# A change to a kernel

A Trainium2 kernel in raw Bass. Each change is traced through the code before it is run; then its result is given, and at the end why.

## The inputs

From the reference program:

~~~python
kernel_name = 'mk_flamingo_gated_d4_seqx_r4_e1ae16'
~~~

The reference program's inputs, by name, type and shape:

~~~text
x: float32 [8, 256, 256]
ctx_1024: float32 [8, 77, 256]
mask_BxS2_bf1: bool [8, 77]
g_xattn: float32 [4]
g_ffn: float32 [4]
L0_xattn_fm_w: float32 [16, 16]
L0_xattn_fm_b: float32 [16]
L0_xattn_fc_w: float32 [256, 512]
L0_xattn_fc_b: float32 [256]
L0_ffn_weight: float32 [256, 256]
L1_xattn_Wq: float32 [256, 256]
L1_xattn_bq: float32 [256]
L1_xattn_Wk: float32 [256, 256]
L1_xattn_bk: float32 [256]
L1_xattn_Wv: float32 [256, 256]
L1_xattn_bv: float32 [256]
L1_ffn_W1: float32 [1024, 256]
L1_ffn_b1: float32 [1024]
L1_ffn_W2: float32 [256, 1024]
L1_ffn_b2: float32 [256]
L2_xattn_wq_w: float32 [256, 256]
L2_xattn_wq_b: float32 [256]
L2_xattn_wk_w: float32 [256, 256]
L2_xattn_wk_b: float32 [256]
L2_xattn_wv_w: float32 [256, 256]
L2_xattn_wv_b: float32 [256]
L2_xattn_wo_w: float32 [256, 256]
L2_xattn_wo_b: float32 [256]
L2_ffn_router_w: float32 [8, 256]
L2_ffn_w1: float32 [8, 256, 1024]
L2_ffn_w2: float32 [8, 1024, 256]
L3_xattn_W1: float32 [256, 256]
L3_xattn_b1: float32 [256]
L3_xattn_W2: float32 [256, 256]
L3_xattn_b2: float32 [256]
L3_xattn_gamma: float32 [256]
L3_xattn_beta: float32 [256]
L3_ffn_weights: float32 [256, 256]
L3_ffn_scale: float32 [256]
L3_ffn_bias: float32 [256]
~~~

## The kernel

This version passes the check below. Parts that the changes do not touch are left out, as marked.

~~~python
B, S, D = 8, 256, 256
P = 128
CH = D // P
TT = B * S // P
TB = S // P
KEYS = 77
NK = B * KEYS
HALF = NK // 2
HEADS = 16
HG = 4
GR = HEADS // HG
GK = HG * KEYS
# ... lines 13 to 18 left out
PAIRS = B // 2
ITEMS = 2 * GR
# ... lines 21 to 24 left out
def build(nc, a, out, phases=8):
# ... lines 26 to 34 left out
    with ctx:
# ... lines 36 to 47 left out
            def past(self, n):
                return n + (self.base + 1)
# ... lines 50 to 55 left out
        class Chain:
            def __init__(self, eng, s, base=0):
                self.eng, self.s, self.base, self.n = eng, s, base, 0
            def step(self, ins):
                self.n += 1
                ins.then_inc(self.s.sem, 1)
            def settle(self):
                self.eng.wait_ge(self.s.sem, self.s.past(self.base + self.n))
            def link(self, ins):
                self.step(ins)
                self.settle()
# ... lines 67 to 73 left out
        x = sb("x", [P, TT, D])
        xkeep = sb("xkeep", [P, TT, D])
# ... lines 76 to 145 left out
        cols = sb("cols", [P, 20])
# ... lines 147 to 180 left out
        topv = sb("topv", [P, TT, 2])
        topi = sb("topi", [P, TT, 2])
        lower = sb("lower", [P, P])
        iota = sb("iota", [P, P + 4 * TT + MT])
        rown = sb("rown", [P, MT], i32)
        dest = sb("dest", [P, MT], i32)
        gate2 = sb("gate2", [P, TT, 2])
# ... lines 188 to 193 left out
        got = experts[:, 0:2 * TT * D].rearrange("p (b k t d) -> p b k t d", b=B, k=2, t=TB)
# ... lines 195 to 199 left out
        spots = ptall[:, 0:2 * TT * MT].bitcast(bf16).rearrange("p (q i j) -> p q i j", i=2, j=MT)
        here = ptall[:, 2 * TT * MT:3 * TT * MT].bitcast(bf16).rearrange("p (q j) -> p q j", j=MT)
# ... lines 202 to 208 left out
        xs_d = nc.dram_tensor("expert_in", [TT * P, D], f32).ap()
        yt_d = nc.dram_tensor("token_out", [3 * B * S + MT * P, D], f32).ap()
        L = (0, 3, 4)
        SC = B * GR
# ... lines 213 to 226 left out
        stat = shared("stat", {0: B, 4: TT})
# ... lines 228 to 232 left out
        done = shared("done", {0: B, 3: TT, 4: TT})
        dve = shared("dve", {4: TT})
        prep_p = {n: counted(f"prep_p{n}") for n in (0,)}
        prep_a = {n: counted(f"prep_a{n}") for n in (0, 4)}
        prep_v = {n: counted(f"prep_v{n}") for n in (0, 1, 3, 4)}
# ... lines 238 to 246 left out
        v2_s = sem("v2_s")
        z2_s = sem("z2_s")
# ... lines 249 to 256 left out
        f_p = shared("f_p", {0: B, 4: TT})
# ... lines 258 to 262 left out
        lg_p = counted("lg_p")
# ... lines 264 to 297 left out
        c8, r8, n8, t8, k8, f8, xb7 = gm, gs, gqm, gf, gk, gq2, gbi
        bet7 = sem("bet7")
        d8 = sem("d8")
        g7 = sem("g7")
        xg7 = sem("xg7")
        bt7 = sem("bt7")
        fold7 = sem("fold7")
        w8p = sem("w8p")
        inv_d = sem("inv_d")
        rt_l = counted("rt_l")
        rt_m = counted("rt_m")
        rt_i = counted("rt_i")
        rt_c = counted("rt_c")
        block = ctx.enter_context(nc.Block())
        TERN = 16
        def rows2(b):
            return x[:, TB * b:TB * b + TB, :]
        def late(n):
            return E * EW + n * EW
        N4 = SC
# ... lines 318 to 324 stand in the diff
               for h in (1, 0, 0, 0)]
        def l5_cols(b):
            return bank(3)[:, 320 + TB * E * b:320 + TB * E * (b + 1)] if b < B // 2 else bank(3)[:, 0:TB * E]
        def top_kb(q, p):
            return kb[p] if q else kb_first[p]
        def top_wk(q, p, c):
            return wk[p][:, CH * (q % 2) + c, :] if q else wq[p][:, c, :]
        def flat(v):
            return v.rearrange("p t n -> p (t n)").rearrange("p (j k) -> p j k", k=KEYS)
        @block.sync
        def _(sp):
            xv = a["x"].rearrange("b (t p) d -> p (b t) d", p=P)
            sp.dma_start(ident[:, :], a["ident"]).then_inc(s_ctx, 16)
            sp.dma_start(ctxn[:, :, :], a["ctx"].rearrange("b k d -> k b d")).then_inc(s_ctx, 16)
            for dst, key in ((lower, "lower"), (iota, "iota"), (hsel, "hsel"), (cols, "cols")):
                sp.dma_start(dst[:, :], a[key]).then_inc(s_cst, 16)
            sp.dma_start(graw[:, :], a["g"].partition_broadcast(P)).then_inc(s_cst, 16)
            sp.dma_start(rows, a["rows"].partition_broadcast(KEYS)).then_inc(s_cst, 16)
            sp.dma_start(row0[:, :], a["row0"]).then_inc(s_cst, 16)
            sp.dma_start(fmw[:, :, :], a["fmw"]).then_inc(s_w[0], 16)
# ... lines 345 to 359 left out
            if phases >= 3:
                sp.wait_ge(f_p[0].sem, f_p[0].past(B))
                sp.dma_start(stage2.rearrange("p (c n) -> p c n", c=FF // P),
                             a["bw2"].rearrange("(c p) n -> p c n", p=P)).then_inc(s_bw2, 16)
            if phases >= 6:
# ... lines 365 to 370 left out
                sp.wait_ge(done[3].sem, done[3].past(TT))
                sp.wait_ge(sc_p[4].sem, sc_p[4].past(ITEMS))
# ... lines 373 to 381 left out
                sp.wait_ge(done[4].sem, done[4].past(TT))
# ... lines 383 to 407 left out
        def _(gp):
# ... lines 409 to 482 left out
            for h in range(2):
                nc.gpsimd.memset(pair2[:, :, :, h, :, 16 - 16 * h:32 - 16 * h].rearrange("p b c h e -> p (b c) h e"),
                                 0.0).then_inc(z2_s, 1)
            gp.wait_ge(s_setp.sem, s_setp.past(3))
            if phases >= 4:
# ... lines 488 to 517 left out
                def top_mask(i):
                    b, u = 2 * (i // ITEMS) + i % 2, i % 2
# ... lines 520 to 523 left out
                def top_shift(i):
# ... lines 525 to 529 left out
                    if i + 2 < N4:
                        top_pads(u)
                def top_keys(q, p, c):
                    if q:
                        gp.wait_ge(sc_p[4].sem, sc_p[4].past(ITEMS * q - 5 + 4 * c + p))
                    if q == 1 and c == 0:
                        gp.wait_ge(done[3].sem, done[3].past(TT))
# ... lines 537 to 546 left out
                def top_norm(i):
                    u = i % 2
                    gp.wait_ge(rc_s, i + 1)
                    pv = flat(pr[u])
                    nc.gpsimd.tensor_tensor(pv, pv, rden[u][:, :].unsqueeze(2).broadcast_to([P, TB * HG, KEYS]),
                                            ALU.mult).then_inc(nm_s, 1)
# ... lines 553 to 567 left out
                            gp.wait_ge(prep_a[4].sem, prep_a[4].past(4))
                        for p in range(2):
                            top_keys(0, p, k - 16)
                    if 0 <= k - 2 < B:
                        post_scale(k - 2, 1e-5, mv_a, rs_a, nm_a, acs, an, ar)
                    if 0 <= k - 6 < B:
                        mid_bias(k - 6)
                        mid_scales(k - 6)
                    if 0 <= k - 10 < B:
                        mid_hidden(k - 10, 0)
                gp.wait_ge(prep_v[4].sem, prep_v[4].past(5))
                top_mask(0)
                for k in range(N4 + 2):
                    if 1 <= k < N4 + 1:
                        top_shift(k - 1)
                    if k >= 2:
                        top_norm(k - 2)
                    q, j = k // ITEMS, k % ITEMS
                    if k + 1 < N4:
                        top_mask(k + 1)
# ... lines 588 to 594 stand in the diff
                    if k - 1 in l5_at:
                        l5_scale(l5_at[k - 1])
                    if k == N4:
                        l5_scale(B // 2)
            if phases >= 5:
                for b in range(B // 2 + 1, B):
                    l5_scale(b)
            if phases >= 6:
                gp.wait_ge(inv_h, 1)
                nc.gpsimd.tensor_tensor(spots[:, :, 1, :], here, iota[:, P + 2 * TT:P + 4 * TT].unsqueeze(2)
                                        .broadcast_to([P, 2 * TT, MT]), ALU.mult).then_inc(inv_q, 1)
                gp.wait_ge(s_kd, B * 16)
                gp.wait_ge(keep_s.sem, keep_s.past(B))
                gp.wait_ge(inv_s.sem, inv_s.past(1))
                for j in range(MT + 6):
                    if j < MT:
                        gp.wait_ge(m_xp.sem, m_xp.past(max(j - 2, 0)))
                        gp.indirect_dma_start(xsb[j % 3], None, xs_d,
                                              bass.IndirectOffsetOnAxis(ap=rown[:, j:j + 1], axis=0)
                                              ).then_inc(s_ld[j % 3], 16)
# ... lines 615 to 652 left out
        def _(ac):
# ... lines 654 to 665 left out
            for j in range(2 * GR):
                ac.wait_ge(prep_p[0].sem, prep_p[0].past(j + 1))
                nc.scalar.activation(kall[:, j // 2, (j % 2) * HALF:(j % 2 + 1) * HALF], bank(j)[:, 0:HALF], ACT.Exp,
                                     bias=cols[:, 0:1]).then_inc(prep_a[0].sem, 1)
# ... lines 670 to 686 left out
            def lx_features(b, r):
# ... lines 688 to 691 left out
                nc.scalar.activation(wk[p][:, :, :].rearrange("p (u r) s -> p u r s", r=2)[:, :, r, :],
                                     bank(2 + r).rearrange("p (u s) -> p u s", u=2), ACT.Exp, bias=cols[:, 0:1]
# ... lines 694 to 703 left out
            def lx_out(b, j):
                i = GR * b + j
                ac.wait_ge(pv_p[0].sem, pv_p[0].past(i + 1))
                if b >= 2:
                    ac.wait_ge(f_p[0].sem, f_p[0].past(b - 1))
# ... lines 709 to 765 left out
            def mid_queries(b):
# ... lines 767 to 770 left out
                for m in range(CH):
                    ins = nc.scalar.activation(wq[p][:, m, :], bank(1)[:, m * S:(m + 1) * S], ACT.Identity,
                                               bias=cols[:, 1 + m:2 + m])
# ... lines 774 to 819 left out
            def mid_keys1(j):
                ac.wait_ge(k1p, j + 1)
                nc.scalar.activation(key1[:, j // 2, (j % 2) * HALF:(j % 2 + 1) * HALF], bank(4)[:, 0:HALF],
                                     ACT.Identity, bias=cols[:, 3 + j // 2:4 + j // 2]).then_inc(k1s, 1)
            def mid_keys2(j):
                ac.wait_ge(k2p, j + 1)
                if j == 0:
                    ac.wait_ge(kb_s[0].sem, kb_s[0].past(B))
                nc.scalar.activation(k2[:, j // 2, (j % 2) * HALF:(j % 2 + 1) * HALF], bank(6)[:, 0:HALF],
                                     ACT.Identity, bias=cols[:, 7 + j // 2:8 + j // 2]).then_inc(prep_a[4].sem, 1)
            if phases >= 4:
                def top_norm(q, p):
                    ac.wait_ge(rstd[4].sem, rstd[4].past(2 * q + p + 1))
                    if q:
                        ac.wait_ge(xtp[4].sem, xtp[4].past(2 * q - 1 + p))
                    else:
                        ac.wait_ge(ft, B)
                    for t in range(TB):
                        ins = nc.scalar.activation(xn[p][:, t, :], x[:, 4 * q + 2 * p + t, :], ACT.Identity,
                                                   bias=nm_l[p][:, t:t + 1], scale=rs_l[p][:, t, :])
                    ins.then_inc(nrm[4].sem, 1)
                def l5_norm(b):
# ... lines 842 to 848 stand in the diff
                    if b >= 2:
                        ac.wait_ge(lg_p.sem, lg_p.past(b - 1))
                    copy(xnT[b % 2][:, :, :].rearrange("p c s -> p (c s)"), bank(2)).then_inc(xts[5].sem, 1)
                def l5_turned_half(b, k):
                    ac.wait_ge(xtp[5].sem, xtp[5].past(b + 1))
                    ac.wait_ge(pv_p[4].sem, pv_p[4].past(k - 2))
                    if b:
                        ac.wait_ge(lg_p.sem, lg_p.past(b))
                    for t in range(TB):
                        ins = copy(xT5[b][:, t, :, :].rearrange("p c s -> p (c s)"), bank(6 + t)[:, S:2 * S])
                    ins.then_inc(xts[5].sem, 1)
                def top_turned(q, sides=range(2)):
                    for p in sides:
                        ac.wait_ge(xtp[4].sem, xtp[4].past(2 * q + p + 1))
                        if q:
                            ac.wait_ge(q_p[4].sem, q_p[4].past(2 * q - 1 + p))
                        else:
                            ac.wait_ge(fm, B)
                        copy(xnT[p][:, :, :].rearrange("p c s -> p (c s)"), bank((4 if q else 2) + p)).then_inc(xts[4].sem, 1)
                def top_queries(q, p):
# ... lines 869 to 871 left out
                    elif q == 1:
                        ac.wait_ge(done[3].sem, done[3].past(TT))
                    elif q == 3 and p == 0:
                        ac.wait_ge(lg_p.sem, lg_p.past(1))
                    for m in range(CH):
                        src = bank((4 if q else 2) + p)[:, m * S:(m + 1) * S]
                        nc.scalar.activation(top_wk(q, p, m), src, ACT.Identity,
                                             bias=cols[:, 12 + m:13 + m], scale=-0.25).then_inc(q_s[4].sem, 1)
                def top_scores(i):
                    u = i % 2
                    ac.wait_ge(sc_p[4].sem, sc_p[4].past(i + 1))
                    if i < 2:
                        ac.wait_ge(ad, B)
                    if i >= 2:
                        ac.wait_ge(s_ab.sem, s_ab.past(i - 1))
                    nc.scalar.activation(topv8[u][:, :, 0:KEYS].rearrange("p (t h) k -> p t h k", t=TB),
                                         ps[u][:, :, 0:GK].rearrange("p t (h k) -> p t h k", h=HG),
                                         ACT.Copy).then_inc(sc_r[4].sem, 1)
                def top_abs(i):
                    u = i % 2
                    ac.wait_ge(sc_d.sem, sc_d.past(i + 1))
                    if i == 0:
                        ac.wait_ge(go, TT)
                    if i >= 2:
                        ac.wait_ge(pt_p[4].sem, pt_p[4].past(i - 1))
                    nc.scalar.activation(flat(pr[u]), topv8[u][:, :, 0:KEYS], ACT.Abs).then_inc(s_ab.sem, 1)
# ... lines 898 to 903 stand in the diff
                            ac.wait_ge(nm_s, i - 1)
                    for j in range(4 * half, 4 * half + 4):
                        row = flat(pr[u])[:, j, :]
                        ins = nc.scalar.activation(row, row, ACT.Exp, scale=mcol[:, b:b + 1], accum_out=ssum[u][:, j:j + 1])
                    if half:
                        ins.then_inc(ex_s[4].sem, 1)
                def top_turned_probs(i):
                    ac.wait_ge(pt_p[4].sem, pt_p[4].past(i + 1))
                    if i >= 2:
                        ac.wait_ge(pv_p[4].sem, pv_p[4].past(i - 1))
                    nc.scalar.activation(pt[i % 2][:, :].rearrange("p (u n) -> p u n", u=2), ps[2][0:KEYS, :, :],
                                         ACT.Copy).then_inc(pt_s[4].sem, 1)
                def top_out(i):
                    q, j, u = i // ITEMS, i % ITEMS, i % 2
                    ac.wait_ge(pv_p[4].sem, pv_p[4].past(i + 1))
                    if q >= 2:
                        ac.wait_ge(f_p[4].sem, f_p[4].past(4 * (q - 1)))
                    copy(oT[u][:, CH * (q % 2) + j // 4, :], bank(6 + u)[:, 0:S]).then_inc(oc_s, 1)
                for k in range(B + 12):
                    if k < 4:
# ... lines 924 to 940 left out
                    if 0 <= k - 6 < B:
                        mid_norm_g(k - 6)
                    if 0 <= k - 11 < B:
                        mid_magic(k - 11, 1)
                    if 0 <= k - 4 < B:
                        mid_exp(k - 4)
                    if 0 <= k - 10 < B:
                        mid_gelu(k - 10, 0)
                    if 0 <= k - 9 < B:
                        mid_turned_g(k - 9)
                    if 0 <= k - 2 < B:
                        mid_norm_a(k - 2)
                    if 0 <= k - 4 < B:
                        mid_probs(k - 4)
                    if 0 <= k - 11 < B:
                        mid_hidden_t(k - 11, 0)
                    if 0 <= k - 10 < B:
                        mid_gelu(k - 10, 1)
                    if k in (14, 15):
                        top_norm(0, k - 14)
# ... lines 961 to 967 stand in the diff
                        top_queries(0, 1)
                for k in range(N4 + 3):
                    if 1 <= k < N4 + 1:
                        top_abs(k - 1)
                    q, j = (k - 1) // ITEMS + 1, (k - 1) % ITEMS
                    if k >= 3 and (k - 3) // 2 % 2:
                        top_out(k - 3)
                    if k + 1 < N4:
                        top_scores(k + 1)
                    if 1 <= k < N4 + 1:
                        top_exp(k - 1, 0)
                    if k and q < PAIRS:
                        if j == 3:
                            top_turned(q)
                        if j in (4, 5):
                            top_queries(q, j - 4)
                    if k - 3 in l5_at:
                        l5_turned_half(l5_at[k - 3], k)
                    if 1 <= k < N4 + 1:
                        top_exp(k - 1, 1)
                    if 2 <= k < N4 + 2:
# ... lines 989 to 998 stand in the diff
                l5_turned(B - 1)
                ac.wait_ge(rt_v.sem, rt_v.past(2))
                nc.scalar.activation(gate2[:, :, 1], gate2[:, :, 0], ACT.Exp).then_inc(rt_a.sem, 1)
            if phases >= 6:
                ac.wait_ge(routed.sem, routed.past(1))
                def gelu(j):
                    ac.wait_ge(m_h.sem, m_h.past(j + 1))
                    if j >= 2:
                        ac.wait_ge(m_y.sem, m_y.past(j - 1))
                    nc.scalar.activation(hidT[j % 2].rearrange("p (v n) -> p v n", v=2), ps[j % 2][:, :, :],
                                         ACT.Gelu).then_inc(m_g.sem, 1)
                def result(j):
                    ac.wait_ge(m_y.sem, m_y.past(j + 1))
                    if j >= 3:
                        ac.wait_ge(s_st[j % 3], 16 * (j // 3))
                    copy(ysb[j % 3], bank(4)[:, 0:D]).then_inc(m_ys.sem, 1)
                for j in range(MT + 1):
                    if j < MT:
                        gelu(j)
# ... lines 1018 to 1020 left out
            def post_relu(b):
# ... lines 1022 to 1027 left out
                for m in range(CH):
                    ins = nc.scalar.activation(wk[p][:, m, :], bank(4)[:, m * S:(m + 1) * S], ACT.Relu,
                                               bias=cols[:, 9 + m:10 + m])
# ... lines 1031 to 1101 left out
        def _(ve):
# ... lines 1103 to 1109 left out
            nc.vector.tensor_tensor(cols[:, 0:1], cols[:, 0:1], cols[:, 15:16], ALU.mult).then_inc(s_set.sem, 1)
# ... lines 1111 to 1125 left out
            for b in range(B):
                ve.wait_ge(prep_p[0].sem, prep_p[0].past(8 + b + 1))
                nc.vector.tensor_copy(v0[:, b, :, :], bank(b)[0:KEYS, :].rearrange("p (h e) -> p h e", h=HEADS)
                                      ).then_inc(prep_v[0].sem, 1)
# ... lines 1130 to 1154 left out
            def lx_sum(b):
                ve.wait_ge(xb_s[0].sem, xb_s[0].past(b + 1))
                ve.wait_ge(f_p[0].sem, f_p[0].past(b + 1))
                nc.vector.scalar_tensor_tensor(rows2(b), bank(0).rearrange("p (t d) -> p t d", t=TB), gates[:, 0:1],
                                               rows2(b), ALU.mult, ALU.add).then_inc(done[0].sem, 1)
            def mid_signs():
                c1 = Chain(ve, prep_v[1])
# ... lines 1162 to 1168 left out
            c3 = Chain(ve, prep_v[3])
# ... lines 1170 to 1208 left out
            def mid_values2(b):
# ... lines 1210 to 1216 left out
                ins.then_inc(v2_s, 1)
            def mid_stats_f(b):
                ve.wait_ge(done[0].sem, done[0].past(b + 1))
# ... lines 1220 to 1286 left out
            def mid_sum_g(b, t):
# ... lines 1288 to 1290 left out
                nc.vector.scalar_tensor_tensor(row, bank(7)[:, 0:D], sm[:, t, 2, b:b + 1], row, ALU.mult, ALU.add
                                               ).then_inc(done[3].sem, 1)
# ... lines 1293 to 1311 left out
            if phases >= 4:
                def top_stats(q, sides=range(2)):
                    ve.wait_ge(done[3].sem, done[3].past(4 * q + 2 * sides[-1] + 2))
                    if q == 0:
                        ve.wait_ge(fr, B)
                    for p in sides:
                        for t in range(TB):
                            nc.vector.bn_stats(st[p][:, t, :], x[:, 4 * q + 2 * p + t, :]).then_inc(dve[4].sem, 1)
                    if q:
                        ve.wait_ge(rstd[4].sem, rstd[4].past(2 * q))
                    for p in sides:
                        for t in range(TB):
                            ve.wait_ge(dve[4].sem, dve[4].past(4 * q + 2 * p + t + 1))
                            nc.vector.bn_aggr(mv[p][:, t, :], st[p][:, t, :]).then_inc(stat[4].sem, 1)
# ... lines 1326 to 1328 left out
                def drop_least(i):
# ... lines 1330 to 1336 left out
                    for half in range(2):
                        for j in range(4 * half, 4 * half + 4):
                            ins = nc.vector.max(m8[u][:, j, :], d[j])
                        ins.then_inc(tk_r.sem, 1)
                    for half in range(2):
                        ve.wait_ge(tk_r.sem, tk_r.past(base + half + 1))
                        for j in range(4 * half, 4 * half + 4):
                            ins = nc.vector.match_replace(d[j], m8[u][:, j, :], d[j], -BIG)
                        ins.then_inc(tk_r.sem, 1)
                    for half in range(2):
                        ve.wait_ge(tk_r.sem, tk_r.past(base + half + 3))
                        for j in range(4 * half, 4 * half + 4):
                            ins = nc.vector.max(m8b[u][:, j, :], d[j])
                        ins.then_inc(tk_r.sem, 1)
                    for half in range(2):
                        ve.wait_ge(tk_r.sem, tk_r.past(base + half + 5))
                        for j in range(4 * half, 4 * half + 4):
                            ins = nc.vector.match_replace(d[j], m8b[u][:, j, :], d[j], -BIG)
                    ins.then_inc(tk_s.sem, 1)
                def top_last(p):
                    ve.wait_ge(f_p[4].sem, f_p[4].past(4 * (PAIRS - 1) + 2 * p + 2))
                    ve.wait_ge(xb_s[4].sem, xb_s[4].past(2 * (PAIRS - 1) + p + 1))
                    two = x[:, 4 * (PAIRS - 1) + 2 * p:4 * (PAIRS - 1) + 2 * p + 2, :]
                    nc.vector.scalar_tensor_tensor(two, bank(p).rearrange("p (t d) -> p t d", t=TB), gates[:, 2:3], two,
                                                   ALU.mult, ALU.add).then_inc(done[4].sem, 2)
                def l5_stats(b):
                    p = b % 2
                    ve.wait_ge(done[4].sem, done[4].past(TB * b + TB))
                    at = [own_v.mark(nc.vector.bn_stats(st_b[p][:, t, :], x[:, TB * b + t, :])) for t in range(TB)]
                    if b >= 2:
                        ve.wait_ge(rstd[5].sem, rstd[5].past(b - 1))
                    for t in range(TB):
                        ve.wait_ge(own_v.sem, at[t])
                        ins = nc.vector.bn_aggr(mv_b[p][:, t, :], st_b[p][:, t, :])
                    ins.then_inc(stat[5].sem, 1)
                def l5_take(b):
                    ve.wait_ge(lg_p.sem, lg_p.past(b + 1))
                    nc.vector.tensor_copy(lg[b % 2][:, :, :], l5_cols(b).rearrange("p (t e) -> p t e", t=TB)
                                          ).then_inc(rt_l.sem, 1)
                def l5_choose(b):
                    p = b % 2
                    ve.wait_ge(rt_l.sem, rt_l.past(b + 1))
                    for t in range(TB):
                        ins = nc.vector.max(m8[p][:, t, :], lg[p][:, t, :])
                    ins.then_inc(rt_m.sem, 1)
                    ve.wait_ge(rt_m.sem, rt_m.past(b + 1))
                    for t in range(TB):
                        ins = nc.vector.max_index(ix[p][:, t, :], m8[p][:, t, :], lg[p][:, t, :])
                    ins.then_inc(rt_i.sem, 1)
                def l5_keep(b):
                    p = b % 2
                    ve.wait_ge(rt_i.sem, rt_i.past(b + 1))
# ... lines 1389 to 1394 stand in the diff
                    l5_choose(b)
                def top_residual(q, m, k):
                    ve.wait_ge(f_p[4].sem, f_p[4].past(4 * q + m + 1))
                    ve.wait_ge(xb_s[4].sem, xb_s[4].past(2 * q + m // 2 + 1))
# ... lines 1399 to 1412 stand in the diff
                    if 0 <= k - 2 < B:
                        mid_sum_f(k - 2)
                    if 0 <= k - 7 < B:
                        mid_most(k - 7)
                    if 1 <= k < 7:
                        mid_ternary(k)
                    if 0 <= k - 6 < B:
                        mid_sum_a(k - 6)
                    if 0 <= k - 5 < B:
                        mid_over(k - 5)
                    if 0 <= k - 11 < B:
                        mid_scaled(k - 11, 1)
# ... lines 1425 to 1430 stand in the diff
                        mid_stats_a(k - 2)
                    if 0 <= k - 8 < B:
                        mid_ints(k - 8)
                    if 0 <= k - 2 < 4:
                        mid_values1(k - 2)
                    if 0 <= k - 11 < B:
                        mid_largest(k - 11, 1)
                    if 0 <= k - 5 < B:
                        mid_values2(k - 5)
                    if k == B + 12:
                        drop_least(0)
                    if 0 <= k - 13 < B:
                        mid_sum_g(k - 13, 1)
                    if 0 <= k - 10 < B:
                        mid_scaled(k - 10, 0)
                    if 0 <= k - 4 < B:
                        mid_soft(k - 4)
                    if 0 <= k - 11 < B:
                        mid_hidden_ints(k - 11, 0)
                    if 0 <= k - 12 < B:
                        mid_sum_g(k - 12, 0)
# ... lines 1452 to 1477 stand in the diff
                    l5_stats(B - 2 + p)
            if phases >= 5:
                for b in range(B // 2, B):
                    l5_pick(b)
                l5_keep(B - 1)
                ve.wait_ge(rt_c.sem, rt_c.past(16))
                c5 = Chain(ve, rt_v)
                oh3 = oh.rearrange("p (q e) -> p q e", e=E)
                c5.link(nc.vector.tensor_tensor(oh3, iota[:, 0:E].unsqueeze(1).broadcast_to([P, 2 * TT, E]),
                                                topi[:, :, :].rearrange("p t k -> p (t k)").unsqueeze(2)
                                                .broadcast_to([P, 2 * TT, E]), ALU.is_equal))
                c5.link(nc.vector.tensor_tensor(gate2[:, :, 0], topv[:, :, 1], topv[:, :, 0], ALU.subtract))
                lead, own = 8 * 16, slice(8 * 16, 24 * 16)
                til, til2, til3, end = small[:, 0:12], small[:, 12:24], small[:, 24:36], small[:, 36:44]
                off, raw = small[:, 48:64], small[:, 64:80]
                where, tl, rr, pos = (small[:, 96 + 32 * k:128 + 32 * k] for k in range(4))
                one = small[:, 224:240]
                c5.step(nc.vector.memset(sum0[:, 0:lead], 0.0))
                c5.step(nc.vector.memset(sum1[:, 0:lead], 0.0))
                c5.step(nc.vector.memset(small[:, 0:36], 0.0))
# ... lines 1498 to 1517 left out
                c5.link(nc.vector.tensor_tensor(cumo.rearrange("p (t n) -> p t n", t=TT),
                                                cum.rearrange("p (t n) -> p t n", t=TT),
                                                off.unsqueeze(1).broadcast_to([P, TT, 16]), ALU.add))
# ... lines 1521 to 1526 left out
                nc.vector.tensor_tensor(here, iota[:, 0:MT].unsqueeze(1).broadcast_to([P, 2 * TT, MT]),
                                        rr.unsqueeze(2).broadcast_to([P, 2 * TT, MT]), ALU.is_equal).then_inc(inv_h, 1)
# ... lines 1529 to 1554 left out
                def tile_weights(j, v):
                    if j:
                        half = m_h if v == 0 else m_hh
                        ve.wait_ge(half.sem, half.past(j))
# ... lines 1559 to 1568 left out
                c5.link(nc.vector.tensor_tensor(v3, v2, iota[:, P + 4 * TT:P + 4 * TT + MT], ALU.mult))
# ... lines 1570 to 1605 left out
            nc.vector.tensor_tensor(cols[:, 9:11], cols[:, 9:11], bank(6)[:, 0:2], ALU.add).then_inc(fold7, 1)
            for c in range(CH):
                nc.vector.tensor_scalar(w3a[:, c, :], w3a[:, c, :], cols[:, 16 + c:17 + c], None, ALU.mult).then_inc(fold7, 1)
# ... lines 1609 to 1708 left out
        def _(pe):
# ... lines 1710 to 1737 left out
            def lx_flip(b):
# ... lines 1739 to 1741 left out
                else:
                    pe.wait_ge(prep_v[0].sem, prep_v[0].past(1))
                if b > 2:
                    pe.wait_ge(done[0].sem, done[0].past(b - 2))
                flip(bank(0), xna[b % 2]).then_inc(xtp[0].sem, 1)
            def lx_queries(b):
# ... lines 1748 to 1751 left out
                else:
                    pe.wait_ge(prep_v[0].sem, prep_v[0].past(8))
                for u in range(2):
                    for r in range(2):
                        half = slice(64 * r, 64 * r + 64)
                        ins = nc.tensor.matmul(bank(2 + r)[:, u * S:(u + 1) * S], fmw[half, r, :], xTa[p][half, u, :],
                                               start=True, stop=True)
                ins.then_inc(q_p[0].sem, 1)
            def lx_scores(b, j):
# ... lines 1761 to 1766 left out
                for t in range(TB):
                    for r in range(2):
                        half = slice(64 * r, 64 * r + 64)
                        ins = nc.tensor.matmul(bank(4 + r)[:, t * 2 * KEYS:(t + 1) * 2 * KEYS],
                                               wk[p][half, j, t * P:(t + 1) * P], kx[p][half, j, :], start=True, stop=True)
# ... lines 1772 to 1793 left out
            def lx_final(b):
                pe.wait_ge(ot_s[0].sem, ot_s[0].past(GR * (b + 1)))
                pe.wait_ge(xts[0].sem, xts[0].past(min(b + 3, B)))
                if b:
                    pe.wait_ge(done[0].sem, done[0].past(b))
# ... lines 1799 to 1804 left out
                ins.then_inc(f_p[0].sem, 1)
# ... lines 1806 to 1862 left out
            def mid_values2(b):
                if b:
                    pe.wait_ge(v2_s, b)
# ... lines 1866 to 1869 left out
            def mid_total(k):
                pe.wait_ge(prep_v[3].sem, prep_v[3].past(k + 1))
# ... lines 1872 to 1875 left out
            def mid_flip_f(b, k):
                pe.wait_ge(fn, b + 1)
                if b == 0:
                    pe.wait_ge(done[0].sem, done[0].past(B))
# ... lines 1880 to 1883 left out
            def mid_signs(b, k):
# ... lines 1885 to 1887 left out
                if b == 0:
                    pe.wait_ge(prep_v[1].sem, prep_v[1].past(2))
# ... lines 1890 to 1926 left out
            def mid_values(b):
# ... lines 1928 to 1930 left out
                else:
                    pe.wait_ge(v1s, 4)
                    pe.wait_ge(prep_v[3].sem, prep_v[3].past(4))
# ... lines 1934 to 1948 left out
            def mid_first(b, t):
# ... lines 1950 to 1953 left out
                else:
                    pe.wait_ge(k1s, 4)
                    pe.wait_ge(v1s, 4)
                    pe.wait_ge(prep_v[3].sem, prep_v[3].past(TERN))
# ... lines 1958 to 1973 left out
            def mid_second(b, t):
                i = TB * b + t
                pe.wait_ge(ghc, i + 1)
                if i:
                    pe.wait_ge(done[3].sem, done[3].past(i))
                else:
                    pe.wait_ge(v2_s, B)
# ... lines 1981 to 1986 left out
            if phases >= 4:
# ... lines 1988 to 2013 left out
                def l5_logits_half(b):
# ... lines 2015 to 2021 left out
                    ins.then_inc(lg_p.sem, 1)
                def top_scores(i):
                    q, j, u = i // ITEMS, i % ITEMS, i % 2
# ... lines 2025 to 2030 left out
                    if i - 3 in top_parts:
                        pe.wait_ge(done[4].sem, done[4].past(top_parts[i - 3] + 1))
# ... lines 2033 to 2042 left out
                def top_probs(i):
                    q, j = (i + 1) // ITEMS + 1, (i + 1) % ITEMS
                    pe.wait_ge(nm_s, i + 1)
                    pe.wait_ge(pt_s[4].sem, pt_s[4].past(i))
                    if q < PAIRS and j == 3:
                        pe.wait_ge(xts[4].sem, xts[4].past(2 * q + 2))
                    elif q < PAIRS and j in (4, 5):
# ... lines 2050 to 2056 left out
                def top_values(i):
                    q, j, u = i // ITEMS, i % ITEMS, i % 2
# ... lines 2059 to 2066 left out
                def l5_flip(b):
                    pe.wait_ge(keep_s.sem, keep_s.past(b + 1))
                    if b == B // 2:
                        pe.wait_ge(sc_r[4].sem, sc_r[4].past(N4))
                        pe.wait_ge(done[4].sem, done[4].past(4 * (PAIRS - 1)))
                    else:
                        pe.wait_ge(xts[5].sem, xts[5].past(b))
                    flip(bank(2), xkeep[:, TB * b:TB * b + TB, :]).then_inc(xtp[5].sem, 1)
                def l5_logits(b):
# ... lines 2076 to 2082 left out
                    ins.then_inc(lg_p.sem, 1)
                def top_final(q, m, k):
                    p, t = m // 2, m % 2
                    pe.wait_ge(oc_s, ITEMS // 2 * q + p + 3)
                    pe.wait_ge(sc_r[4].sem, sc_r[4].past(min(k + 2, N4)))
                    if q == PAIRS - 1:
                        pe.wait_ge(done[4].sem, done[4].past(4 * q))
                    for h in range(CH):
                        dst = ps[(k + 1) % 2][:, h, 512 - P:512]
                        if q == PAIRS - 1:
# ... lines 2093 to 2096 left out
                    ins.then_inc(f_p[4].sem, 1)
                for k in range(B + 13):
# ... lines 2099 to 2108 left out
                    if 0 <= k - 10 < B:
                        mid_flip_g(k - 10, k)
                    if 0 <= k - 1 < B:
                        mid_flip_f(k - 1, k)
                    if 0 <= k - 12 < B:
                        mid_flip_h(k - 12, 0)
                    if 0 <= k - 5 < B:
                        mid_flip_p(k - 5)
                    if 0 <= k - 2 < 4:
                        mid_values1(k - 2)
                    if 0 <= k - 4 < B:
                        mid_queries(k - 4, k)
                    if 0 <= k - 5 < B:
                        mid_values2(k - 5)
                    if 0 <= k - 13 < B:
                        mid_second(k - 13, 1)
                    if 0 <= k - 10 < B:
                        mid_first(k - 10, 0)
                    if 0 <= k - 1 < 2:
                        mid_total(k - 1)
# ... lines 2129 to 2135 stand in the diff
                        mid_flip_a(k - 3, k)
                    if 0 <= k - 4 < B:
                        mid_scores(k - 4)
                    if k in (15, 16):
                        top_turn(0, [k - 15])
# ... lines 2141 to 2156 stand in the diff
                    if 2 <= k < N4 + 2:
                        top_probs(k - 2)
                        if k - 2 in l5_at:
                            l5_flip_half(l5_at[k - 2], k)
# ... lines 2161 to 2166 stand in the diff
                        if j == 3:
                            top_turn(q + 1)
                        if j in (4, 5):
                            top_queries(q + 1, j - 4)
                    if k >= N4 + 2:
# ... lines 2172 to 2178 stand in the diff
                l5_logits(B - 1)
                pe.wait_ge(rt_v.sem, rt_v.past(1))
                nc.tensor.matmul(bank(1)[:, 0:256], ones[:, :], oh, start=True, stop=True).then_inc(rt_p.sem, 1)
                nc.tensor.matmul(bank(0)[:, 0:256], lower[:, :], oh, start=True, stop=True).then_inc(rt_p.sem, 1)
                pe.wait_ge(inv_q, 1)
                for k in range(4):
                    pe.wait_ge(inv_v.sem, inv_v.past(k + 1))
                    for v in range(8):
                        ins = nc.tensor.matmul(bank(2)[:, 0:2 * MT], onehot[k % 2][:, v, :],
                                               spots[:, 8 * k + v, :, :], start=k == 0 and v == 0,
                                               stop=k == 3 and v == 7)
                    ins.then_inc(inv_p.sem, 1)
            if phases >= 6:
                pe.wait_ge(routed.sem, routed.past(1))
                pe.wait_ge(s_we, 2 * E * 16)
                def rows_t(j):
                    pe.wait_ge(s_ld[j % 3], 16 * (j // 3) + 16)
                    pe.wait_ge(m_xs.sem, m_xs.past(j))
                    for c in range(CH):
                        ins = nc.tensor.transpose(bank(5)[:, c * P:(c + 1) * P], xsb[j % 3][:, c * P:(c + 1) * P],
                                                  ident[:, :])
                    ins.then_inc(m_xp.sem, 1)
                def first(j):
# ... lines 2202 to 2204 left out
                    for v in (1, 0):
# ... lines 2206 to 2211 left out
                        half = m_hh if v else m_h
                        ins.then_inc(half.sem, 1)
# ... lines 2214 to 2232 left out
            for m in range(CH):
                for c in range(CH):
                    ins = nc.tensor.matmul(bank(6)[:, m:m + 1], w3a[:, c, m * P:(m + 1) * P], cols[:, 18 + c:19 + c],
# ... lines 2236 to 2329 left out
def kernel(**inputs):
# ... lines 2331 to 2342 left out
    cols = np.zeros((128, 20), np.float32)
    cols[:, 0] = np.tile(i["L0_xattn_fm_b"], 8)
    cols[:, 15] = np.where(p // 16 % 2 == 0, 1.0, -1.0)
    for n, key in ((1, "L1_xattn_bq"), (3, "L1_xattn_bk"), (5, "L2_xattn_wq_b"), (7, "L2_xattn_wk_b"), (9, "L3_xattn_b1"),
                   (16, "L3_xattn_gamma"), (18, "L3_xattn_beta")):
        cols[:, n:n + 2] = i[key].reshape(2, 128).T
# ... lines 2349 to 2356 left out
    given = {
# ... lines 2358 to 2363 left out
        "iota": iota, "hsel": hsel, "cols": cols,
# ... lines 2365 to 2390 left out
~~~

## The check

Each version is built for the chip and then run in the instruction-level simulator with its race detector on. The run must end, and the outputs must be finite and agree with the reference within bounds. A version can fail by a data race, a semaphore race, a deadlock, NaN or inf, wrong values, a read of memory that it has not written, or a refusal by the build. The simulator fills memory that was never written with NaN and refuses most reads of bytes that still belong to an earlier tile.

## Change 1, to the kernel above

~~~diff
--- before.py
+++ after.py
@@ -318,7 +318,8 @@
         val2 = vall[:, 0:B * HEADS * 32].rearrange("p (b h e) -> p b h e", b=B, h=HEADS)
         pair2 = vall[:, 0:B * HEADS * 32].rearrange("p (b c s h e) -> p b c s h e", b=B, c=CH, s=2, h=HG)
         k2 = kall[:, CH:2 * CH, :]
-        top_parts = {ITEMS * q + 10 + (0, 4, 5, 6)[m]: 4 * q + m for q in range(PAIRS - 1) for m in range(4)}
+        top_parts = {ITEMS * q + 10 + (m if q == PAIRS - 2 else (0, 4, 5, 6)[m]): 4 * q + m
+                     for q in range(PAIRS - 1) for m in range(4)}
         l5_at = {16: 0, 20: 1, 24: 2, 28: 3}
         l5_logit_at = {23: 0, 27: 1, 31: 2}
         xT5 = [wk[0][:, CH * h:CH * h + CH, :].rearrange("p c s -> p (c s)").rearrange("p (t c s) -> p t c s", t=TB, c=CH)
@@ -588,7 +589,7 @@
                     if k < N4 and j in (4, 5):
                         top_bias(q, j - 4)
                     if q + 1 < PAIRS:
-                        if j == 0:
+                        if j == (0 if q else 2):
                             top_scale(q + 1)
                         if j in (2, 3, 6, 7):
                             top_keys(q + 1, j % 2, j // 4)
@@ -842,7 +843,8 @@
                     p = b % 2
                     ac.wait_ge(rstd[5].sem, rstd[5].past(b + 1))
                     if b >= B // 2:
-                        ac.wait_ge(f_p[4].sem, f_p[4].past(TT - 2 if b < B - 2 else TT))
+                        last = 4 * (PAIRS - 2)
+                        ac.wait_ge(f_p[4].sem, f_p[4].past((last + 2, last + 6, last + 4, last + 8)[b - B // 2]))
                     post_norm(xkeep[:, TB * b:TB * b + TB, :], rows2(b), rs_b[p], nm_b[p]).then_inc(keep_s.sem, 1)
                 def l5_turned(b):
                     ac.wait_ge(xtp[5].sem, xtp[5].past(b + 1))
@@ -898,6 +900,8 @@
                 def top_exp(i, half):
                     u = i % 2
                     b = 2 * (i // ITEMS) + u
+                    if i == 0 and half == 0:
+                        ac.wait_ge(prep_v[4].sem, prep_v[4].past(5))
                     if half == 0:
                         ac.wait_ge(s_ab.sem, s_ab.past(i + 1))
                         if i >= 2:
@@ -961,7 +965,7 @@
                     if k in (16, 17):
                         top_turned(0, [k - 16])
                     if k == 18:
-                        ac.wait_ge(prep_v[4].sem, prep_v[4].past(5))
+                        ac.wait_ge(prep_v[4].sem, prep_v[4].past(1))
                         top_queries(0, 0)
                     if k == 19:
                         top_scores(0)
@@ -989,10 +993,12 @@
                         top_turned_probs(k - 2)
                     if k - 1 in l5_at:
                         l5_norm(l5_at[k - 1])
-                    if k // ITEMS + 1 < PAIRS and k % ITEMS in (1, 2):
-                        top_norm(k // ITEMS + 1, k % ITEMS - 1)
+                    if k == N4:
+                        l5_norm(B // 2)
+                    early = 1 if k >= ITEMS else 2
+                    if k // ITEMS + 1 < PAIRS and 0 <= k % ITEMS - early < 2:
+                        top_norm(k // ITEMS + 1, k % ITEMS - early)
             if phases >= 5:
-                l5_norm(B // 2)
                 for b in range(B // 2 + 1, B):
                     l5_norm(b)
                     l5_turned(b - 1)
@@ -1389,6 +1395,8 @@
                     nc.vector.tensor_copy(topv[:, TB * b:TB * b + TB, :], m8[p][:, 0:2, 0:2]).then_inc(rt_c.sem, 1)
                     nc.vector.tensor_copy(topi[:, TB * b:TB * b + TB, :], ix[p][:, :, 0:2]).then_inc(rt_c.sem, 1)
                 def l5_pick(b):
+                    if b == 0:
+                        ve.wait_ge(lg_p.sem, lg_p.past(B // 2))
                     l5_take(b)
                     if b:
                         l5_keep(b - 1)
@@ -1399,14 +1407,16 @@
                     src = ps[(k + 1) % 2][:, :, 512 - P:512]
                     row = x[:, 4 * q + m, :].rearrange("p (h n) -> p h n", h=CH)
                     nc.vector.scalar_tensor_tensor(row, src, gates[:, 2:3], row, ALU.mult, ALU.add).then_inc(done[4].sem, 1)
-                def top_masks():
+                def top_biases():
                     ve.wait_ge(s_w[4], 5 * 16)
                     c4 = Chain(ve, prep_v[4])
+                    c4.link(nc.vector.tensor_scalar(cols[:, 12:14], cols[:, 5:7], -0.25, None, ALU.mult))
+                def top_masks():
+                    c4 = Chain(ve, prep_v[4], 1)
                     c4.link(nc.vector.tensor_copy(mrow, mrow8[:, :]))
                     c4.link(nc.vector.tensor_reduce(mcol[:, :], mrow.rearrange("p (b k) -> p b k", b=B), AX.X, ALU.max))
                     c4.link(nc.vector.tensor_scalar(mcol[:, :], mcol[:, :], -1.0, None, ALU.mult))
                     c4.link(nc.vector.tensor_scalar(mrow, mrow, -BIG, BIG, ALU.mult, ALU.add))
-                    c4.link(nc.vector.tensor_scalar(cols[:, 12:14], cols[:, 5:7], -0.25, None, ALU.mult))
                 for k in range(B + 13):
                     if 1 <= k < B:
                         mid_stats_f(k)
@@ -1425,6 +1435,8 @@
                         mid_largest(k - 11, 0)
                     if 0 <= k - 12 < B:
                         mid_hidden_ints(k - 12, 1)
+                    if k == 19:
+                        top_masks()
                     if 0 <= k - 6 < B:
                         mid_stats_g(k - 6)
                     if 0 <= k - 2 < B:
@@ -1452,26 +1464,24 @@
                     if k in (13, 14):
                         top_stats(0, [k - 13])
                     if k == 17:
-                        top_masks()
-                top_stats(1)
+                        top_biases()
                 for k in range(N4 + 2):
                     if 1 <= k < N4:
                         drop_least(k)
                     elif k:
                         top_sums(k - 2)
+                    if k == 1:
+                        top_stats(1)
                     if k == N4:
-                        l5_stats(B // 2)
+                        for b in range(2):
+                            l5_stats(B // 2 + b)
                     if k % ITEMS == ITEMS - 1 and k // ITEMS + 2 < PAIRS:
                         top_stats(k // ITEMS + 2)
                     if k in top_parts:
                         top_residual(top_parts[k] // 4, top_parts[k] % 4, k)
                     if k in l5_at:
                         l5_stats(l5_at[k])
-                    if k == N4:
-                        for b in range(2):
-                            l5_pick(b)
-                l5_stats(B // 2 + 1)
-                for b in range(2, B // 2):
+                for b in range(B // 2):
                     l5_pick(b)
                 for p in range(2):
                     top_last(p)
@@ -2129,7 +2139,6 @@
                     if 0 <= k - 12 < B:
                         mid_flip_h(k - 12, 1)
                         if k == B + 11:
-                            pe.wait_ge(prep_v[4].sem, prep_v[4].past(5))
                             top_scores(0)
                         mid_second(k - 12, 0)
                     if 0 <= k - 3 < B:
@@ -2141,16 +2150,17 @@
                     if k in (17, 18):
                         top_queries(0, k - 17)
                 top_scores(1)
-                pe.wait_ge(done[3].sem, done[3].past(TT))
-                pe.wait_ge(v2_s, B)
-                pe.wait_ge(z2_s, 2)
                 for k in range(N4 + 4):
                     q, j = k // ITEMS, k % ITEMS
                     if k + 2 < N4:
                         top_scores(k + 2)
+                    if k == 2:
+                        pe.wait_ge(done[3].sem, done[3].past(TT))
+                        pe.wait_ge(v2_s, B)
+                        pe.wait_ge(z2_s, 2)
                     if k == N4:
                         pe.wait_ge(sc_r[4].sem, sc_r[4].past(N4))
-                        pe.wait_ge(done[4].sem, done[4].past(top_parts[k - 2] + 1))
+                        pe.wait_ge(done[4].sem, done[4].past(4 * (PAIRS - 1)))
                         l5_logits_half(B // 2 - 1)
                     if k in top_parts:
                         top_final(top_parts[k] // 4, top_parts[k] % 4, k)
@@ -2161,6 +2171,7 @@
                         if k - 3 in l5_at:
                             pe.wait_ge(xts[5].sem, xts[5].past(l5_at[k - 3] + 1))
                         if k == N4 + 1:
+                            l5_flip(B // 2)
                             top_final(PAIRS - 1, 0, k)
                         top_values(k - 2)
                     if q + 1 < PAIRS:
@@ -2172,7 +2183,6 @@
                         for m in range(1, 2) if k == N4 + 2 else range(2, 4):
                             top_final(PAIRS - 1, m, k)
             if phases >= 5:
-                l5_flip(B // 2)
                 for b in range(B // 2 + 1, B):
                     l5_flip(b)
                     l5_logits(b - 1)
~~~

### Trace

1. The hunks in order.
- `top_parts`: for q=2 the keys become 26, 27, 28, 29 instead of 26, 30, 31, 32 (values 8..11). This moves finals and residuals in `ps[0]`/`ps[1]`.
- GpSimd: `top_scale(1)` moves from k=0 to k=2.
- `l5_norm`: thresholds on `f_p[4]` become 10, 14, 12, 16 for b=4..7 (were 14, 14, 16, 16).
- `top_exp`: new wait `prep_v[4]` 5 at i=0.
- ScalarE k=18: the wait falls from 5 to 1.
- ScalarE: `l5_norm(4)` moves into k=32, and `top_norm(1, p)` to k=2, 3.
- VectorE: `l5_pick(0)` first waits `lg_p` 4; `top_masks` splits into `top_biases` (k=17) and `top_masks` (k=19); `top_stats(1)` moves to k=1; `l5_stats(4)` and `l5_stats(5)` run at k=32; all four picks run after the loop.
- TensorE: the `prep_v[4]` wait is removed before `top_scores(0)`; three waits move to k=2; the wait at k=32 becomes `done[4]` 12; `l5_flip(4)` moves to k=33.

2. `prep_v[4]` counts. `top_biases` links once: count 1. `top_masks` starts with `Chain(ve, prep_v[4], 1)`, so its four `settle` calls wait for 2, 3, 4 and 5. The total stays 5. Each link waits for its own step, so the mrow and mcol dependences remain ordered on VectorE, where the Trainium skill's VectorE page says the drain alone does not make a read-after-write safe.

3. Who reads what the split wrote? `cols[:, 12:14]` is read in ScalarE's `top_queries`, after count 1, which is the bias itself. `mcol` is read by `top_exp` as `scale=mcol[:, b:b + 1]`; its first use at i=0 now waits for 5, and later items follow on the same queue. GpSimd waits for 5 before `top_mask(0)`. The `s_w[4]` wait stays in `top_biases`, ahead of `top_masks` on the same engine.

4. What did TensorE lose with the removed wait? Scores read queries that ScalarE produces after `prep_v[4]` 1, and `top_biases` sits at the same k=17 as the old block, so earlier VectorE work still lies behind that increment. The score's own waits fall in omitted lines. No printed TensorE line reads mrow or mcol.

5. Does moving the `done[3]`, `v2_s` and `z2_s` waits expose anything? At k=0, 1 and 2, before the wait, only scores 2, 3 and 4 are issued, in the score pairs `ps[0]`/`ps[1]`, which items 0 and 1 already used without these waits. The first `top_probs(0)` and `top_values(0)`, writing `ps[2]` and bank 6, come later in trip k=2. There is no key of `top_parts` before 10, so no final intervenes. The value operands are still covered.

6. First-pair schedule, tested for a cycle. VectorE k=1: `drop_least(1)`, then `top_stats(1)`. GpSimd k=2: `top_shift(1)`, `top_norm(0)`, `top_mask(3)`, `top_scale(1)`. ScalarE k=2: `top_turned_probs(0)`, then `top_norm(1, 0)` on `rstd` 3; at k=3 `top_norm(1, 1)` on `rstd` 4. TensorE k=3 issues `top_probs(1)`, which ScalarE's k=3 needs, before `top_turn(1)`, which needs ScalarE's k=3. At ScalarE k=4, j=3 runs `top_turned(1)`. The chain always points to an earlier point in program order. Later pairs keep scale at j=0 and norms at `k % ITEMS` 1, 2.

7. New finals at 26..29. At k=26, `ps[1]` columns 384..511 are used after `sc_r` 28, so score 27 has been read. `oc_s` must be 11 for m=0, 1: outs 18, 19, 22, 23 give 9..12, and out 22 is at ScalarE k=25. For m=2, 3 it is 12, out 23 at k=26. Both precede.

8. Could the next score collide with the residual's read? `if i - 3 in top_parts:` makes score 29 wait `done[4]` 9, score 30 wait 10, score 31 wait 11. The PSUM page says an access by two engines to one bank and quadrant collides even at other columns, and these waits keep them apart. The final at k=29 uses `ps[0]` after `sc_r` 31; no score 32 exists, and `top_final(3, ...)` waits `done[4]` 12.

9. Is there a wait cycle among consecutive finals? TensorE k=28 needs ScalarE's `top_scores(29)`, preceded by `top_abs(27)`, which rests on item 27's selection and shift. Score 29 itself was issued at TensorE k=27 after VectorE's residual of k=26. VectorE k=27 needs no final later than TensorE k=27's. The same spacing already runs at 14, 15, 16. `xb_s[4]` for q=2 comes from `top_bias` at k=20, 21.

10. Lower `f_p` thresholds: may `l5_norm(4)` write xkeep early? The allocation that would explain the wait is left out. The sequence 10, 14, 12, 16 matches the last reads of `oT[0]` for q=2, `oT[0]` for q=3, `oT[1]` for q=2 and `oT[1]` for q=3: each oT holds two chunks per q parity, and finals count 8+2, 12+2, 8+4, 12+4. Its x rows are finished, since `rstd[5]` follows `l5_stats(4)`, which waits `done[4]` 10.

11. Tail order. VectorE k=32 runs `l5_stats(4)` and `l5_stats(5)` (`done[4]` 10 and 12, met by k=29; `rstd[5]` 3 and 4, met by GpSimd k=29). GpSimd k=32 scales b=4; ScalarE k=32 normalises it; TensorE k=33 flips it. ScalarE's `l5_norm(4)` needs `f_p` 10, long past. GpSimd's `top_norm(31)` at k=33 comes after that scale, but `top_probs(31)` needs nothing of flip 4. No loop closes.

12. Bank 2 for flip 4: `l5_flip` waits `sc_r` 32 and `done[4]` 12, so score 31 and the k=28 residual are read. For the picks, VectorE reads bank 3 columns 320..383 after `lg_p` 4. Logits 3 follow `sc_r` 32, so neither ScalarE reads nor score writes share that bank then; flip 4 writes bank 2. Scores end at column 308 and finals start at 384, so the logits survive. The wait of later `l5_logits(4)` lies in omitted lines, which the change leaves alone.

13. Pick buffers: take(2) reuses `lg[0]` after `l5_keep(0)` in pick 1 waited `rt_i` 1. `top_last` then needs `f_p` 14 and 16, which TensorE issues without waiting on the picks. `l5_stats(6)` waits `rstd[5]` 5 before replacing `mv_b[0]`.

14. Weighing: no fault followed from the printed lines. The riskiest access is the early write of xkeep at ScalarE k=32, closed by the `(last + 2, last + 6, last + 4, last + 8)` wait matching the oT reads. Next are the packed finals, closed by the `i - 3 in top_parts` wait. The forecast is a pass, with the omitted alias as the remaining doubt.

Verdict before the run: it passes the check (chance of passing: 84 in 100).

### Result

The version passed the check. It also gave the right result on a Trainium2 chip.

## Why change 1 passed

A near version failed with a data race:

~~~text
PsumBankConflict: PSUM bank conflict (core 0): DVE READ(ps1) and the earlier PE WRITE(ps1) both use PSUM bank 3, partitions 0-31, and nothing orders them: the earlier instruction is PE instruction #1858 and engine DVE is only synchronized with PE instructions through #1850.
Prior Instruction I-11860 :  PE Matmult out=[dt.float32@ps1_set+888:[[1024, 128], [1, 8]]] in=[dt.float32@rwT_set+8:[[16, 128], [1, 8]], dt.float32@wk0_set+384:[[1024, 128], [1, 128]]] start_tensor_calc=False stop_tensor_calc=True tile_size=(128, 128) tile_position=(0, 0)  update:S[lg_p]++1
[cut]
~~~

From that version to this one:

~~~diff
--- before.py
+++ after.py
@@ -1396,4 +1396,6 @@
                     nc.vector.tensor_copy(topi[:, TB * b:TB * b + TB, :], ix[p][:, :, 0:2]).then_inc(rt_c.sem, 1)
                 def l5_pick(b):
+                    if b == 0:
+                        ve.wait_ge(lg_p.sem, lg_p.past(B // 2))
                     l5_take(b)
                     if b:
~~~

The fragile place is bank 3. `l5_cols` puts logits 0 to 3 there, at columns 320 to 383, 16 per b, and `l5_take` copies them out on VectorE. Waiting `lg_p` b+1 covers only the matmuls up to that group's last; TensorE may still be writing a later group to the same bank.

Before the change, picks 0 and 1 followed the k=32 residual. Its `f_p[4]` wait for 12 named a final that TensorE issued after `l5_logits_half(B // 2 - 1)`, so all four groups had been written. The new `top_parts` puts that twelfth final at k=29, while logits 3 stay at k=32, so the implied order is gone. `ve.wait_ge(lg_p.sem, lg_p.past(B // 2))` restores it: four increments before the first pick.

The near version lacks only those two lines. Its message names I-11860, writing `ps1_set+888`: 888 − 512 = 376, the second token tile of logits 3 (368 to 383), with `S[lg_p]++1`. DVE knew PE through #1850, not #1858. The reader's id is cut; likely it is a take for b below 3.

The rule is the message's and the Trainium skill's PSUM page's: two engines in one bank and quadrant collide even at different columns.

The trace in hindsight. The forecast was right. Step 12 decided it: picks read bank 3 columns 320..383 "after `lg_p` 4", which is the line the near version lacks. It did not say that moving the finals to 26..29 removed the earlier order through `f_p[4]` 12, and step 14 ranked the `xkeep` write as riskiest, where the near run broke at the picks. Step 10 rested on a left-out alias ("The allocation that would explain the wait is left out"); steps 4 and 12 left waits in omitted lines open. The pass in the simulator and the right result on the chip give no sign of a fault there; they do not show the alias itself.

To carry over. When a change moves PSUM evacuations or the finals they waited behind, check that each VectorE read of a bank waits for every TensorE write still due in that bank and quadrant, not only for the columns it reads, or that the write itself waits for the read.
